# Trace-order scheduling of the attention and MLP jobs per token group, with the final stage for the last two units enabled again

A Trainium2 kernel in Tile, reviewed for correctness before it was run.

## The reference

~~~python
import numpy as np
import jax
import jax.numpy as jnp
def _softmax(x, axis=-1):
    return jax.nn.softmax(x, axis=axis)
def _gelu(x):
    return jax.nn.gelu(x, approximate=True)
def _silu(x):
    return jax.nn.silu(x)
def _sigmoid(x):
    return jax.nn.sigmoid(x)
def _layernorm(x, axis=-1, eps=1e-05):
    m = jnp.mean(x, axis=axis, keepdims=True)
    v = jnp.var(x, axis=axis, keepdims=True)
    return (x - m) / jnp.sqrt(v + eps)
def _scatter_add(tgt, idx, src, axis=0):
    return tgt.at[idx].add(src)
def _segment_sum(src, seg, n):
    return jax.ops.segment_sum(src, seg, n)
kernel_name = 'mk_cond_seq_d2_seqx_r4_2b03b8'
def setup_inputs(seed: int=0):
    np.random.seed(seed)
    _w = jnp.asarray
    def _rec_inputs():
        import jax
        import jax.numpy as jnp
        _rk = jax.random.key(seed)
        x = -0.0003929 + 0.9999 * jax.random.normal(jax.random.fold_in(_rk, 1), (32, 64, 512), jnp.float32)
        _lenS = 64 - jax.random.randint(jax.random.fold_in(_rk, 7), (32,), 0, max(1, 64 // 4) + 1, jnp.int32)
        _lenS2 = 64 - jax.random.randint(jax.random.fold_in(_rk, 8), (32,), 0, max(1, 64 // 4) + 1, jnp.int32)
        pos_BxS = jnp.broadcast_to(jnp.arange(64, dtype=jnp.int32), (32, 64))
        cond_2048 = 0.00782532 + 1.00527 * jax.random.normal(jax.random.fold_in(_rk, 12), (32, 512), jnp.float32)
        return (x, pos_BxS, cond_2048)
    x, pos_BxS, cond_2048 = _rec_inputs()
    def _L0_cond_setup():
        import jax, jax.numpy as jnp
        import numpy as np
        HIDDEN, NQ, NKV, HD, INTER = (512, 8, 1, 64, 2048)
        B, S = (4, 512)
        EPS = 1e-06
        ROPE_BASE = 10000.0
        def ada_rms(x, t, w, tw):
            n = x * jax.lax.rsqrt(jnp.mean(jnp.square(x), axis=-1, keepdims=True) + EPS)
            scale = t @ tw.T
            return n * (w * (1.0 + scale))[:, None, :]
        def apply_rope(x, pos_ids):
            half = HD // 2
            inv_freq = 1.0 / ROPE_BASE ** (jnp.arange(0, HD, 2, dtype=jnp.float32) / HD)
            ang = pos_ids.astype(jnp.float32)[:, :, None] * inv_freq
            cos = jnp.concatenate([jnp.cos(ang), jnp.cos(ang)], axis=-1)[:, None]
            sin = jnp.concatenate([jnp.sin(ang), jnp.sin(ang)], axis=-1)[:, None]
            x1, x2 = (x[..., :half], x[..., half:])
            rot = jnp.concatenate([-x2, x1], axis=-1)
            return x * cos + rot * sin
        key = jax.random.key(seed)
        ks = jax.random.split(key, 12)
        f32 = jnp.float32
        inp = {'x': jax.random.normal(ks[0], (B, S, HIDDEN), f32), 'pos_ids': jnp.broadcast_to(jnp.arange(S, dtype=jnp.int32), (B, S)), 'time_emb': jax.random.normal(ks[1], (B, HIDDEN), f32), 'ln1_w': jnp.ones((HIDDEN,), f32), 'ln1_tw': jax.random.normal(ks[2], (HIDDEN, HIDDEN), f32) * 0.02, 'ln2_w': jnp.ones((HIDDEN,), f32), 'ln2_tw': jax.random.normal(ks[3], (HIDDEN, HIDDEN), f32) * 0.02, 'Wq': jax.random.normal(ks[4], (NQ * HD, HIDDEN), f32) * 0.02, 'Wk': jax.random.normal(ks[5], (NKV * HD, HIDDEN), f32) * 0.02, 'Wv': jax.random.normal(ks[6], (NKV * HD, HIDDEN), f32) * 0.02, 'Wo': jax.random.normal(ks[7], (HIDDEN, NQ * HD), f32) * 0.02, 'Wg': jax.random.normal(ks[8], (INTER, HIDDEN), f32) * 0.02, 'Wu': jax.random.normal(ks[9], (INTER, HIDDEN), f32) * 0.02, 'Wd': jax.random.normal(ks[10], (HIDDEN, INTER), f32) * 0.02}
        return inp
    _L0_cond_all = _L0_cond_setup()
    _L0_cond_in = {k: v for k, v in _L0_cond_all.items() if k in ('ln1_w', 'ln1_tw', 'ln2_w', 'ln2_tw', 'Wq', 'Wk', 'Wv', 'Wo', 'Wg', 'Wu', 'Wd')}
    del _L0_cond_all
    def _L1_cond_setup():
        import jax, jax.numpy as jnp
        import numpy as np
        D_MODEL = 512
        N_HEADS = 16
        N_KV_HEADS = 4
        HEAD_DIM = D_MODEL // N_HEADS
        N_GROUPS = N_HEADS // N_KV_HEADS
        BLOCK_SIZE = 128
        WINDOW = 64
        GLOBAL_EVERY = 64
        LATENT = 128
        ROPE_THETA = 10000.0
        LN_EPS = 1e-05
        def _rope_tables(T, dtype):
            freqs = 1.0 / ROPE_THETA ** (jnp.arange(0, HEAD_DIM, 2, dtype=jnp.float32) / HEAD_DIM)
            emb = jnp.arange(T, dtype=jnp.float32)[:, None] * freqs[None, :]
            cos = jnp.concatenate([jnp.cos(emb), jnp.cos(emb)], axis=-1).astype(dtype)
            sin = jnp.concatenate([jnp.sin(emb), jnp.sin(emb)], axis=-1).astype(dtype)
            return (cos, sin)
        def _rotate_half(x):
            h = x.shape[-1] // 2
            return jnp.concatenate([-x[..., h:], x[..., :h]], axis=-1)
        def _sparse_mask(T):
            idx = jnp.arange(T)
            blk = idx // BLOCK_SIZE
            future_block = blk[None, :] > blk[:, None]
            outside_window = jnp.abs(idx[None, :] - idx[:, None]) > WINDOW
            global_visible = jnp.broadcast_to((idx % GLOBAL_EVERY == 0)[None, :], (T, T))
            return outside_window & ~global_visible | future_block
        key = jax.random.key(seed)
        ks = jax.random.split(key, 9)
        B, T = (2, 512)
        s = 0.02
        return {'x': jax.random.normal(ks[0], (B, T, D_MODEL), jnp.float32), 't_emb': jax.random.normal(ks[1], (B, D_MODEL), jnp.float32), 'W_ada': jax.random.normal(ks[2], (2 * D_MODEL, D_MODEL), jnp.float32) * s, 'b_ada': jnp.zeros((2 * D_MODEL,), jnp.float32), 'Wq': jax.random.normal(ks[3], (N_HEADS * HEAD_DIM, D_MODEL), jnp.float32) * s, 'Wkd': jax.random.normal(ks[4], (LATENT, D_MODEL), jnp.float32) * s, 'Wku': jax.random.normal(ks[5], (N_KV_HEADS * HEAD_DIM, LATENT), jnp.float32) * s, 'Wvu': jax.random.normal(ks[6], (N_KV_HEADS * HEAD_DIM, LATENT), jnp.float32) * s, 'Wo': jax.random.normal(ks[7], (D_MODEL, N_HEADS * HEAD_DIM), jnp.float32) * s}
    _L1_cond_all = _L1_cond_setup()
    _L1_cond_in = {k: v for k, v in _L1_cond_all.items() if k in ('W_ada', 'b_ada', 'Wq', 'Wkd', 'Wku', 'Wvu', 'Wo')}
    del _L1_cond_all
    return {'x': x, 'pos_BxS': pos_BxS, 'cond_2048': cond_2048, 'L0_cond_ln1_w': _L0_cond_in['ln1_w'], 'L0_cond_ln1_tw': _L0_cond_in['ln1_tw'], 'L0_cond_ln2_w': _L0_cond_in['ln2_w'], 'L0_cond_ln2_tw': _L0_cond_in['ln2_tw'], 'L0_cond_Wq': _L0_cond_in['Wq'], 'L0_cond_Wk': _L0_cond_in['Wk'], 'L0_cond_Wv': _L0_cond_in['Wv'], 'L0_cond_Wo': _L0_cond_in['Wo'], 'L0_cond_Wg': _L0_cond_in['Wg'], 'L0_cond_Wu': _L0_cond_in['Wu'], 'L0_cond_Wd': _L0_cond_in['Wd'], 'L1_cond_W_ada': _L1_cond_in['W_ada'], 'L1_cond_b_ada': _L1_cond_in['b_ada'], 'L1_cond_Wq': _L1_cond_in['Wq'], 'L1_cond_Wkd': _L1_cond_in['Wkd'], 'L1_cond_Wku': _L1_cond_in['Wku'], 'L1_cond_Wvu': _L1_cond_in['Wvu'], 'L1_cond_Wo': _L1_cond_in['Wo']}
def reference(x, pos_BxS, cond_2048, L0_cond_ln1_w, L0_cond_ln1_tw, L0_cond_ln2_w, L0_cond_ln2_tw, L0_cond_Wq, L0_cond_Wk, L0_cond_Wv, L0_cond_Wo, L0_cond_Wg, L0_cond_Wu, L0_cond_Wd, L1_cond_W_ada, L1_cond_b_ada, L1_cond_Wq, L1_cond_Wkd, L1_cond_Wku, L1_cond_Wvu, L1_cond_Wo):
    import jax
    import jax.numpy as jnp
    def _L0_cond_ref(x, pos_ids, time_emb, ln1_w, ln1_tw, ln2_w, ln2_tw, Wq, Wk, Wv, Wo, Wg, Wu, Wd):
        import jax, jax.numpy as jnp
        import numpy as np
        HIDDEN, NQ, NKV, HD, INTER = (512, 8, 1, 64, 2048)
        B, S = (4, 512)
        EPS = 1e-06
        ROPE_BASE = 10000.0
        def ada_rms(x, t, w, tw):
            n = x * jax.lax.rsqrt(jnp.mean(jnp.square(x), axis=-1, keepdims=True) + EPS)
            scale = t @ tw.T
            return n * (w * (1.0 + scale))[:, None, :]
        def apply_rope(x, pos_ids):
            half = HD // 2
            inv_freq = 1.0 / ROPE_BASE ** (jnp.arange(0, HD, 2, dtype=jnp.float32) / HD)
            ang = pos_ids.astype(jnp.float32)[:, :, None] * inv_freq
            cos = jnp.concatenate([jnp.cos(ang), jnp.cos(ang)], axis=-1)[:, None]
            sin = jnp.concatenate([jnp.sin(ang), jnp.sin(ang)], axis=-1)[:, None]
            x1, x2 = (x[..., :half], x[..., half:])
            rot = jnp.concatenate([-x2, x1], axis=-1)
            return x * cos + rot * sin
        b, s, _ = x.shape
        g = NQ // NKV
        res = x
        h = ada_rms(x, time_emb, ln1_w, ln1_tw)
        q = (h @ Wq.T).reshape(b, s, NQ, HD).transpose(0, 2, 1, 3)
        k = (h @ Wk.T).reshape(b, s, NKV, HD).transpose(0, 2, 1, 3)
        v = (h @ Wv.T).reshape(b, s, NKV, HD).transpose(0, 2, 1, 3)
        q = apply_rope(q, pos_ids)
        k = apply_rope(k, pos_ids)
        qg = q.reshape(b, NKV, g, s, HD)
        scores = jnp.einsum('bkgsd,bktd->bkgst', qg, k) / jnp.sqrt(jnp.float32(HD))
        attn = jax.nn.softmax(scores, axis=-1)
        ctx = jnp.einsum('bkgst,bktd->bkgsd', attn, v)
        ctx = ctx.reshape(b, NQ, s, HD).transpose(0, 2, 1, 3).reshape(b, s, NQ * HD)
        x = res + ctx @ Wo.T
        res = x
        h = ada_rms(x, time_emb, ln2_w, ln2_tw)
        mlp = jax.nn.silu(h @ Wg.T) * (h @ Wu.T) @ Wd.T
        return res + mlp
    def _L1_cond_ref(x, t_emb, W_ada, b_ada, Wq, Wkd, Wku, Wvu, Wo):
        import jax, jax.numpy as jnp
        import numpy as np
        D_MODEL = 512
        N_HEADS = 16
        N_KV_HEADS = 4
        HEAD_DIM = D_MODEL // N_HEADS
        N_GROUPS = N_HEADS // N_KV_HEADS
        BLOCK_SIZE = 128
        WINDOW = 64
        GLOBAL_EVERY = 64
        LATENT = 128
        ROPE_THETA = 10000.0
        LN_EPS = 1e-05
        def _rope_tables(T, dtype):
            freqs = 1.0 / ROPE_THETA ** (jnp.arange(0, HEAD_DIM, 2, dtype=jnp.float32) / HEAD_DIM)
            emb = jnp.arange(T, dtype=jnp.float32)[:, None] * freqs[None, :]
            cos = jnp.concatenate([jnp.cos(emb), jnp.cos(emb)], axis=-1).astype(dtype)
            sin = jnp.concatenate([jnp.sin(emb), jnp.sin(emb)], axis=-1).astype(dtype)
            return (cos, sin)
        def _rotate_half(x):
            h = x.shape[-1] // 2
            return jnp.concatenate([-x[..., h:], x[..., :h]], axis=-1)
        def _sparse_mask(T):
            idx = jnp.arange(T)
            blk = idx // BLOCK_SIZE
            future_block = blk[None, :] > blk[:, None]
            outside_window = jnp.abs(idx[None, :] - idx[:, None]) > WINDOW
            global_visible = jnp.broadcast_to((idx % GLOBAL_EVERY == 0)[None, :], (T, T))
            return outside_window & ~global_visible | future_block
        B, T, C = x.shape
        proj = t_emb @ W_ada.T + b_ada
        scale, shift = (proj[:, :C], proj[:, C:])
        mu = jnp.mean(x, axis=-1, keepdims=True)
        var = jnp.mean(jnp.square(x - mu), axis=-1, keepdims=True)
        h = (x - mu) * jax.lax.rsqrt(var + LN_EPS)
        h = h * (1.0 + scale[:, None, :]) + shift[:, None, :]
        q = (h @ Wq.T).reshape(B, T, N_HEADS, HEAD_DIM).transpose(0, 2, 1, 3)
        c_kv = h @ Wkd.T
        k = (c_kv @ Wku.T).reshape(B, T, N_KV_HEADS, HEAD_DIM).transpose(0, 2, 1, 3)
        v = (c_kv @ Wvu.T).reshape(B, T, N_KV_HEADS, HEAD_DIM).transpose(0, 2, 1, 3)
        cos, sin = _rope_tables(T, x.dtype)
        cos, sin = (cos[None, None], sin[None, None])
        q = q * cos + _rotate_half(q) * sin
        k = k * cos + _rotate_half(k) * sin
        k_exp = jnp.repeat(k, N_GROUPS, axis=1)
        v_exp = jnp.repeat(v, N_GROUPS, axis=1)
        mask = _sparse_mask(T)
        scores = jnp.einsum('bhtd,bhsd->bhts', q, k_exp) / jnp.sqrt(jnp.asarray(HEAD_DIM, x.dtype))
        scores = jnp.where(mask[None, None], jnp.asarray(-jnp.inf, x.dtype), scores)
        attn = jax.nn.softmax(scores, axis=-1)
        y = jnp.einsum('bhts,bhsd->bhtd', attn, v_exp)
        out = y.transpose(0, 2, 1, 3).reshape(B, T, C) @ Wo.T
        return x + out
    x = _L0_cond_ref(x, pos_BxS, cond_2048, L0_cond_ln1_w, L0_cond_ln1_tw, L0_cond_ln2_w, L0_cond_ln2_tw, L0_cond_Wq, L0_cond_Wk, L0_cond_Wv, L0_cond_Wo, L0_cond_Wg, L0_cond_Wu, L0_cond_Wd)
    x = _L1_cond_ref(x, cond_2048, L1_cond_W_ada, L1_cond_b_ada, L1_cond_Wq, L1_cond_Wkd, L1_cond_Wku, L1_cond_Wvu, L1_cond_Wo)
    return x
_drawn_inputs = setup_inputs
def setup_inputs(seed=0):
    import zlib
    import numpy as np
    out = dict(_drawn_inputs(seed))
    spreads = {'L0_cond_ln1_w': (1.0, 0.6), 'L0_cond_ln2_w': (1.0, 0.2), 'L1_cond_b_ada': (0.0, 0.8)}
    factors = {'L0_cond_ln1_tw': 4.042,
     'L0_cond_Wq': 6.386,
     'L0_cond_Wk': 6.358,
     'L1_cond_W_ada': 2.734,
     'L1_cond_Wq': 8.0,
     'L1_cond_Wku': 8.0}
    for name, (base, spread) in spreads.items():
        noise = np.random.default_rng([zlib.crc32(name.encode()), seed]).standard_normal(out[name].shape)
        drawn = base * np.exp(spread * noise) if base else spread * noise
        out[name] = jnp.asarray(drawn.astype(out[name].dtype))
    for name, factor in factors.items():
        out[name] = (out[name] * factor).astype(out[name].dtype)
    return out
~~~

## The kernel before

This version deadlocked:

~~~text
DeadlockException: Deadlock detected!
Tile h2_3_2794 (needed by I-2797, InstTensorTensor from kernel.py::274) is waiting for a slot of tag 'h2' of pool 'wk' (bufs=2); all of that tag's slots are held by h2_1_988, h2_2_1790.
Tile r_c2_2883 (needed by I-2884, InstActivation from kernel.py::259) is waiting for a slot of tag 'r' of pool 'wk' (bufs=2); all of that tag's slots are held by r_a7_2844, r_b6_2822.
Tile mw_52_3377 (needed by I-3378, InstDMACopy from kernel.py::136) is waiting for a slot of tag 'mw' of pool 'wk' (bufs=4); all of that tag's slots are held by mw_48_3175, mw_49_3250, mw_50_3302, mw_51_3319.
If the tiles on a line above must be live at the same time, raise bufs= for their tag or give some of them another tag.
  line 715, in kernel: with tile.TileContext(nc) as tc:
~~~

~~~python
from contextlib import ExitStack
import numpy as np
import concourse.bass as bass
import concourse.tile as tile
from concourse import mybir
from concourse._compat import with_exitstack
from concourse.masks import make_identity
F32 = mybir.dt.float32
I32 = mybir.dt.int32
AF = mybir.ActivationFunctionType
ALU = mybir.AluOpType
AX = mybir.AxisListType
PSUM = bass.MemoryType.PSUM
P = 128
B, S, D = 32, 64, 512
T = B * S
KC = D // P
UT = 256
US = UT // S
NU = T // UT
GT = 512
NG = T // GT
FF = 2048
NF = FF // P
HD0, HALF0 = 64, 32
HD1, HALF1 = 32, 16
NKV1 = 4
LAT = 128
EPS0, EPS1 = 1e-6, 1e-5
INV_FREQ0 = (
    1.0, 0.7498942, 0.56234133, 0.4216965, 0.31622776, 0.23713736,
    0.17782794, 0.13335215, 0.1, 0.074989416, 0.05623413, 0.04216965,
    0.03162278, 0.023713736, 0.017782794, 0.013335215, 0.01, 0.0074989423,
    0.0056234132, 0.004216965, 0.0031622779, 0.0023713738, 0.0017782794, 0.0013335214,
    0.001, 0.0007498942, 0.0005623413, 0.0004216965, 0.0003162278, 0.00023713738,
    0.00017782794, 0.00013335215,
)
TURN = (0.15911865234375, 3.628432750701904e-05, 6.4192136051133275e-09, 1.4247115856860781e-12)
ROUND = 12582912.0
TWO_PI = float(np.nextafter(np.float32(2 * np.pi), np.float32(0)))
C_COND, C_VECS, C_CS1, C_MASK, C_FREQ = 0, KC * B, KC * B + 16, KC * B + 16 + 2 * S, KC * B + 20 + 2 * S
C_ALL = C_FREQ + 1
class Job:
    def __init__(self, pieces, total=1.0, rank=0):
        self.pieces, self.total, self.rank = pieces, total, rank
        self.done, self.ready = 0.0, 0.0
class Order:
    def __init__(self):
        self.now = 0.0
    def run(self, jobs, until=None, width=99):
        waiting = [j for j in jobs if j.rank > 0]
        live = [j for j in jobs if j.rank <= 0]
        while True:
            while waiting and sum(j.rank > 0 for j in live) < width:
                live.append(waiting.pop(0))
            if not live or (until is not None and until not in live):
                return live + waiting
            able = [j for j in live if j.ready <= self.now] or [min(live, key=lambda j: j.ready)]
            job = min(able, key=lambda j: (max(j.rank, 0), j.done / j.total))
            self.now = max(self.now, job.ready)
            got = next(job.pieces, None)
            if got is None:
                live.remove(job)
                continue
            cost, latency = got
            self.now += cost
            job.done += cost
            job.ready = self.now + latency
@with_exitstack
def two_blocks(ctx: ExitStack, tc: tile.TileContext, a: dict, out: bass.AP):
    nc = tc.nc
    const = ctx.enter_context(tc.tile_pool(name="const", bufs=1))
    wk = ctx.enter_context(tc.tile_pool(name="wk", bufs=2))
    psum = ctx.enter_context(tc.tile_pool(name="psum", bufs=2, space=PSUM))
    BANKS = {"at": 2, "gu": 2, "acc": 4}
    def bank(tag, name):
        return psum.tile([P, 512], F32, tag=tag, name=name, bufs=BANKS[tag])
    homes = {"now": ("at",), "n": 0}
    def abank(name):
        tags = homes["now"]
        homes["n"] += 1
        return bank(tags[homes["n"] % len(tags)], name)
    def fixed(tag, shape, dtype=F32):
        return const.tile(shape, dtype, tag=tag, name=tag)
    def work(tag, shape, name, bufs=2):
        return wk.tile(shape, F32, tag=tag, name=name, bufs=bufs)
    ident = fixed("ident", [P, P])
    make_identity(nc, ident)
    ones = fixed("ones", [P, P])
    nc.gpsimd.memset(ones, 1.0 / D)
    spread = fixed("spread", [P, US, P])
    nc.gpsimd.memset(spread, 0.0)
    for q in range(US):
        rows = slice(q * HALF0, (q + 1) * HALF0)
        block = ident[rows, rows].unsqueeze(1).to_broadcast([HALF0, 4, HALF0])
        nc.gpsimd.tensor_copy(spread[rows, q].rearrange("p (q f) -> p q f", f=HALF0), block)
    sign_of = fixed("sign_of", [P, 1])
    nc.vector.memset(sign_of[:64], 1.0)
    nc.vector.memset(sign_of[64:], -1.0)
    eps0 = fixed("eps0", [P, 1])
    nc.gpsimd.memset(eps0, EPS0)
    eps1 = fixed("eps1", [P, 1])
    nc.gpsimd.memset(eps1, EPS1)
    small = fixed("small", [P, C_ALL])
    nc.sync.dma_start(small, a["small"])
    condT = small[:, C_COND:C_VECS].rearrange("p (k b) -> p k b", b=B)
    vecs = small[:, C_VECS:C_CS1]
    cs1 = small[:, C_CS1:C_MASK].rearrange("p (w s) -> p w s", s=S)
    kmask = small[:, C_MASK:C_FREQ]
    freq = small[:, C_FREQ:C_ALL]
    kblk0 = [fixed(f"kblk0{i}", [P, US, 2, S]) for i in range(2)]
    vblk0 = [fixed(f"vblk0{i}", [P, US, 2, S]) for i in range(2)]
    vblk1 = [fixed(f"vblk1{i}", [P, US, 2, 2 * HD1]) for i in range(2)]
    s0a = fixed("s0a", [P, KC, B])
    s0b = fixed("s0b", [P, KC, B])
    s1 = fixed("s1", [P, KC, B])
    t1 = fixed("t1", [P, KC, B])
    angle = fixed("angle", [P, 2, NU * S])
    wqkv = fixed("wqkv", [P, KC, 640])
    wo0 = fixed("wo0", [P, KC, D])
    wq1 = fixed("wq1", [P, KC, D])
    wkd = fixed("wkd", [P, KC, LAT])
    wkv1 = fixed("wkv1", [P, 2, P])
    wo1 = fixed("wo1", [P, KC, D])
    x_units = {}
    XB = NU - 1
    def load_x(u):
        xt = work("x", [P, KC, UT], f"x_{u}", XB)
        nc.sync.dma_start(xt, a["x"][u])
        x_units[u] = xt
    MW = 4
    chunks = {}
    def load_chunks(upto):
        for j in range(len(chunks), min(upto, NG * NF)):
            t = work("mw", [P, 3, 512], f"mw_{j}", MW)
            nc.sync.dma_start(t, a["wmlp"][j % NF])
            chunks[j] = t
    mods = []
    def load_mod(i):
        if i < 2:
            t = work("h2", [P, KC, D], f"mod_{i}", 2)
            nc.sync.dma_start(t, a["mod"][i])
            mods.append([t[:, :, c * P : (c + 1) * P] for c in range(KC)])
            return
        mods.append([])
        for j in range(2):
            t = work("mw", [P, KC, D // 2], f"mod_{i}_{j}", MW)
            nc.sync.dma_start(t, a["mod"][i][:, :, j * 256 : (j + 1) * 256])
            mods[i] += [t[:, :, c * P : (c + 1) * P] for c in range(2)]
    load_mod(0)
    load_x(0)
    posi = work("pT", [P, GT], "posi", 3).bitcast(I32)
    nc.sync.dma_start(posi, a["pos"])
    nc.sync.dma_start(wqkv, a["wqkv"])
    load_x(1)
    load_mod(1)
    nc.sync.dma_start(wo0, a["wo0"])
    load_mod(2)
    load_mod(3)
    load_x(2)
    load_x(3)
    def modulation(i):
        dst = (s0a, s0b, s1, t1)[i]
        ps = abank(f"ps_mod{i}")
        for k in range(KC):
            for c in range(KC):
                nc.tensor.matmul(
                    ps[c * B : (c + 1) * B, :P],
                    condT[:, k, :],
                    mods[i][c][:, k, :],
                    start=(k == 0),
                    stop=(k == KC - 1),
                )
        rows = work("latT", [P, UT], f"rows_{i}", 1)[:, :P]
        nc.vector.tensor_copy(rows, ps[:, :P])
        yield 1.2, 0.5
        pt = abank(f"pt_mod{i}")
        nc.tensor.transpose(pt[:, :P], rows, ident)
        got = pt[:, :P].rearrange("p (c b) -> p c b", b=B)
        v = vecs[:, KC * i : KC * (i + 1)].unsqueeze(2).to_broadcast([P, KC, B])
        if i < 2:
            nc.vector.scalar_tensor_tensor(dst, got, 1.0, v, ALU.add, ALU.mult)
        elif i == 2:
            nc.vector.scalar_tensor_tensor(dst, got, 1.0, v, ALU.add, ALU.add)
        else:
            nc.vector.tensor_tensor(dst, got, v, ALU.add)
        yield 0.1, 0.0
    def angles(u0, u1):
        cols = slice(u0 * S, u1 * S)
        def room(tag, name, bufs):
            return work(tag, [P, 512], f"{name}_{u0}", bufs)[:, : (u1 - u0) * S]
        posf, sign = room("u", "posf", 2), room("v", "sign", 2)
        ang, lo, hi, prod = (room("p", n, 4) for n in ("ang", "lo", "hi", "prod"))
        acc, rnd = angle[:, 0, cols], angle[:, 1, cols]
        nc.vector.tensor_copy(posf, posi[:, cols])
        nc.vector.tensor_scalar(sign, posf, 0.0, None, ALU.is_ge)
        nc.vector.tensor_scalar(sign, sign, 2.0, -1.0, ALU.mult, ALU.add)
        nc.vector.tensor_tensor(posf, posf, sign, ALU.mult)
        nc.vector.tensor_scalar(ang, posf, freq, None, ALU.mult)
        nc.vector.scalar_tensor_tensor(lo, ang, 4097.0, ang, ALU.mult, ALU.subtract)
        nc.vector.scalar_tensor_tensor(hi, ang, 4097.0, lo, ALU.mult, ALU.subtract)
        nc.vector.tensor_tensor(lo, ang, hi, ALU.subtract)
        def fraction(dst, src):
            nc.vector.tensor_scalar(rnd, src, ROUND, ROUND, ALU.add, ALU.subtract)
            nc.vector.tensor_tensor(dst, src, rnd, ALU.subtract)
        first = True
        for piece, turn in ((hi, 0), (hi, 1), (lo, 0), (hi, 2), (lo, 1)):
            nc.vector.tensor_scalar(prod, piece, TURN[turn], None, ALU.mult)
            if first:
                fraction(acc, prod)
                first = False
            else:
                fraction(prod, prod)
                nc.vector.tensor_tensor(acc, acc, prod, ALU.add)
        nc.vector.scalar_tensor_tensor(acc, lo, TURN[2], acc, ALU.mult, ALU.add)
        nc.vector.scalar_tensor_tensor(acc, ang, TURN[3], acc, ALU.mult, ALU.add)
        fraction(prod, acc)
        nc.vector.tensor_scalar(lo, prod, 0.25, None, ALU.add)
        fraction(hi, lo)
        nc.scalar.activation(acc, hi, AF.Sin, scale=TWO_PI)
        nc.scalar.activation(rnd, prod, AF.Sin, scale=TWO_PI)
        nc.vector.tensor_tensor(rnd, rnd, sign, ALU.mult)
    def tables(u, r):
        ps = abank(f"tab_{u}").rearrange("p (i b s) -> p i b s", i=2, s=S)
        for b in range(US):
            nc.tensor.matmul(
                ps[:, :, b], spread[:, b], angle[:, :, u * S : (u + 1) * S], start=True, stop=True
            )
        cs = work("cs", [P, 2, UT], f"cs_{u}", 2)
        cos, sin = cs[:, 0], cs[:, 1]
        ps = ps.rearrange("p i b s -> p i (b s)")
        nc.vector.tensor_tensor(cos, ps[:, 0], r, ALU.mult)
        nc.vector.scalar_tensor_tensor(sin, ps[:, 1], sign_of, r, ALU.mult, ALU.mult)
        return cos, sin
    def per_seq(s, u):
        return s[:, :, US * u : US * (u + 1)].unsqueeze(3).to_broadcast([P, KC, US, S])
    def by_seq(ap):
        return ap.rearrange("p c (b s) -> p c b s", s=S)
    def all_chunks(row):
        return row.unsqueeze(1).to_broadcast([P, KC, UT])
    RING = {"h": 4, "p": 4, "pT": 3, "sq": 1, "latT": 1, "kr": 1}
    def space(room, tag, columns, name):
        if room is not None and tag in room:
            return room[tag].pop(0)[:, :columns]
        return work(tag, [P, columns], f"{name}", RING.get(tag, 2))
    def mean_of(t, lean, name):
        if lean:
            ps = abank(name)
            for k in range(KC):
                nc.tensor.matmul(ps[:, :UT], ones, t[:, k], start=(k == 0), stop=(k == KC - 1))
        else:
            nc.gpsimd.tensor_tensor(t[:, 0:2], t[:, 0:2], t[:, 2:4], ALU.add)
            nc.gpsimd.tensor_tensor(t[:, 0], t[:, 0], t[:, 1], ALU.add)
            yield 0.0, 3.5
            ps = abank(name)
            nc.tensor.matmul(ps[:, :UT], ones, t[:, 0], start=True, stop=True)
        return ps[:, :UT]
    def inverse_root(mean, eps, r):
        nc.scalar.activation(r, mean, AF.Sqrt, bias=eps)
        nc.vector.reciprocal(r, r)
    def rms(u, s, h, lean, name):
        x = x_units[u]
        sq = work("h" if lean else "sq", [P, KC, UT], f"sq_{name}", 4 if lean else 1)
        nc.scalar.activation(sq, x, AF.Square)
        if lean:
            c = KC // 2
            for e, part in ((nc.vector, slice(0, c)), (nc.gpsimd, slice(c, KC))):
                to = h[:, part].rearrange("p c (b s) -> p c b s", s=S)
                of = x[:, part].rearrange("p c (b s) -> p c b s", s=S)
                by = s[:, part, US * u : US * (u + 1)].unsqueeze(3).to_broadcast([P, c, US, S])
                e.tensor_tensor(to, of, by, ALU.mult)
            yield 0.0, 1.5
        else:
            nc.gpsimd.tensor_tensor(by_seq(h), by_seq(x), per_seq(s, u), ALU.mult)
        ps = yield from mean_of(sq, lean, f"ms_{name}")
        r = work("r", [P, UT], f"r_{name}", 2)
        inverse_root(ps, eps0, r)
        return r
    def project(ps, w, cols, h):
        for k in range(KC):
            nc.tensor.matmul(ps, w[:, k, cols], h[:, k, :], start=(k == 0), stop=(k == KC - 1))
    def rotate(dst, src, cos, sin, shape, name, room=None):
        rows = dst.shape[0]
        half = rows // 2
        lo, hi = slice(0, half), slice(half, rows)
        u, v = (space(room, tag, 512, f"{tag}_{name}") for tag in "uv")
        def cut(t, r):
            t = t[r, : shape[1] * shape[2]]
            return t.rearrange("p (c t) -> p c t", t=shape[2])
        every = slice(0, rows)
        nc.vector.tensor_tensor(cut(u, every), src[every], cos, ALU.mult)
        nc.vector.tensor_tensor(cut(v, lo), src[hi], sin[hi], ALU.mult)
        nc.vector.tensor_tensor(cut(v, hi), src[lo], sin[lo], ALU.mult)
        nc.gpsimd.tensor_tensor(dst, cut(u, every), cut(v, every), ALU.add)
    def softmax(sc, scale, name, p):
        heads = [P, 8, S]
        s3 = sc.rearrange("p (h k) -> p h k", k=S)
        mx = work("mx", [P, 8], f"mx_{name}", 3)
        nc.vector.tensor_reduce(mx, s3, AX.X, ALU.max)
        p3 = p.rearrange("p (h k) -> p h k", k=S)
        nc.vector.tensor_tensor(p3, s3, mx.unsqueeze(2).to_broadcast(heads), ALU.subtract)
        nc.scalar.activation(p, p, AF.Exp, scale=scale)
        sm = work("sm", [P, 8], f"sm_{name}", 3)
        nc.vector.tensor_reduce(sm, p3, AX.X, ALU.add)
        nc.vector.reciprocal(sm, sm)
        nc.gpsimd.tensor_tensor(p3, p3, sm.unsqueeze(2).to_broadcast(heads), ALU.mult)
        return p
    def turned(p, name, pT):
        pp = abank(f"pp_{name}").rearrange("p (c t) -> p c t", c=KC)
        for c in range(KC):
            nc.tensor.transpose(pp[:, c, :], p[:, c * P : (c + 1) * P], ident)
        nc.scalar.copy(pT, pp.rearrange("p c t -> p (c t)"))
        return pT
    def output(u, cT, w, name, last=False):
        x = x_units[u]
        for h in range(2):
            po = abank(f"po_{name}_{h}").rearrange("p (c t) -> p c t", c=2)
            for c in range(2):
                o = 2 * h + c
                project(po[:, c], w, slice(o * P, (o + 1) * P), cT)
            part = slice(2 * h, 2 * h + 2)
            nc.vector.tensor_tensor(x[:, part], x[:, part], po, ALU.add)
            if last:
                nc.sync.dma_start(out[u][:, part], x[:, part])
            yield 3.4, 0.0
    h2s = {}
    def attention0(u, lean=False, early=None):
        g = u // 2
        half = slice((u % 2) * UT, (u % 2 + 1) * UT)
        kb, vb = kblk0[u % 2], vblk0[u % 2]
        h = work("h", [P, KC, UT], f"h0_{u}", 4)
        norm = rms(u, s0a, h, lean, f"a{u}")
        yield next(norm)
        if early:
            early()
        r = yield from norm
        cos, sin = tables(u, r)
        yield 1.0, 0.0
        qT = work("qT", [P, KC, UT], f"qT0_{u}", 2)
        def query(i):
            q = abank(f"q0_{u}_{i}").rearrange("p (c t) -> p c t", c=2)
            for c in range(2):
                project(q[:, c], wqkv, slice((2 * i + c) * P, (2 * i + c + 1) * P), h)
            two = [P, 2, UT]
            rotate(
                qT[:, 2 * i : 2 * i + 2],
                q,
                cos.unsqueeze(1).to_broadcast(two),
                sin.unsqueeze(1).to_broadcast(two),
                two,
                f"q0_{u}_{i}",
            )
        query(0)
        yield 3.4, 0.0
        kv = abank(f"kv0_{u}")
        project(kv[:, :UT], wqkv, slice(D, D + P), h)
        ku = work("u", [P, 512], f"ku_{u}")[:HD0, :UT]
        kw = work("v", [P, 512], f"kw_{u}")[:HD0, :UT]
        a_, b_ = slice(0, HALF0), slice(HALF0, HD0)
        nc.vector.tensor_tensor(ku, kv[:HD0, :UT], cos[:HD0], ALU.mult)
        nc.vector.tensor_tensor(kw[a_], kv[b_, :UT], sin[HD0 : HD0 + HALF0], ALU.mult)
        nc.vector.tensor_tensor(kw[b_], kv[a_, :UT], sin[a_], ALU.mult)
        vT = work("vT", [P, US, 2, S], f"vT_{u}", 1)
        twice = [HD0, US, 2, S]
        nc.vector.tensor_tensor(
            vT[HD0:],
            kv[HD0:, :UT].rearrange("p (b s) -> p b s", s=S).unsqueeze(2).to_broadcast(twice),
            r[HD0:].rearrange("p (b s) -> p b s", s=S).unsqueeze(2).to_broadcast(twice),
            ALU.mult,
        )
        for i, part in enumerate((a_, b_)):
            for hh in range(2):
                to = slice((2 * i + hh) * HALF0, (2 * i + hh + 1) * HALF0)
                ins = [t[part].rearrange("p (b s) -> p b s", s=S) for t in (ku, kw)]
                nc.vector.tensor_tensor(kb[to, :, hh, :], *ins, ALU.add)
        yield 1.7, 0.0
        query(1)
        yield 3.4, 0.0
        vt = abank(f"vt_{u}").rearrange("p (b d) -> p b d", d=P)
        for b in range(US):
            nc.tensor.transpose(vt[:, b, :HD0], vT[HD0:, b].rearrange("p r s -> p (r s)"), ident[HD0:, HD0:])
        for i in range(2):
            rows = slice(i * S, (i + 1) * S)
            nc.scalar.copy(vb[rows, :, i, :], vt[rows, :, :HD0])
        yield 0.3, 4.5
        ps = []
        for t in range(2):
            sc = abank(f"sc0_{u}_{t}")
            for c in range(KC):
                for b in range(2):
                    rows = slice(b * S, (b + 1) * S)
                    cols = slice((2 * t + b) * S, (2 * t + b + 1) * S)
                    nc.tensor.matmul(
                        sc[rows, c * P : (c + 1) * P],
                        qT[:, c, cols],
                        kb[:, 2 * t + b].rearrange("p h k -> p (h k)"),
                        start=True,
                        stop=True,
                    )
            ps.append(softmax(sc, HD0**-0.5, f"0_{u}_{t}", space(None, "p", 512, f"p0_{u}_{t}")))
            yield 1.0, 5.0 * t
        cT = work("h", [P, KC, UT], f"cT0_{u}", 4)
        for t in range(2):
            pT = turned(ps[t], f"0_{u}_{t}", space(None, "pT", 512, f"pT0_{u}_{t}")).rearrange("p (c t) -> p c t", c=KC)
            yield 0.5, 1.2
            cx = abank(f"cx0_{u}_{t}").rearrange("p (b c s) -> p b c s", b=2, c=KC)
            for b in range(2):
                nc.tensor.matmul(
                    cx[:, b],
                    vb[:, 2 * t + b].rearrange("p r d -> p (r d)"),
                    pT[:, :, b * S : (b + 1) * S],
                    start=True,
                    stop=True,
                )
            to = cT[:, :, t * P : (t + 1) * P].rearrange("p c (b s) -> p b c s", s=S)
            for b in range(2):
                nc.scalar.copy(to[:, b], cx[:, b])
            yield 0.9, 1.5 * t
        yield from output(u, cT, wo0, f"0_{u}")
        if u % 2 == 0:
            h2s[g] = work("h2", [P, KC, GT], f"h2_{g}", 2)
        h = h2s[g][:, :, half]
        r = yield from rms(u, s0b, h, lean, f"b{u}")
        nc.vector.tensor_tensor(h, h, all_chunks(r), ALU.mult)
        yield 0.43, 0.0
    def attention1(u, room=None):
        vb = room["vb"] if room else vblk1[u % 2]
        x = x_units[u]
        lean = room is not None and "h" in room
        def tile4(tag, name):
            return space(room, tag, KC * UT, name).rearrange("p (c t) -> p c t", t=UT)
        h = tile4("h", f"h1_{u}")
        if lean:
            mean = yield from mean_of(x, True, f"mean_{u}")
        else:
            sums = tile4("sq", f"sum_{u}")
            nc.gpsimd.tensor_tensor(sums[:, 0:2], x[:, 0:2], x[:, 2:4], ALU.add)
            nc.gpsimd.tensor_tensor(sums[:, 0], sums[:, 0], sums[:, 1], ALU.add)
            yield 0.0, 3.5
            mean = abank(f"mean_{u}")[:, :UT]
            nc.tensor.matmul(mean, ones, sums[:, 0], start=True, stop=True)
        nc.vector.tensor_tensor(h, x, all_chunks(mean), ALU.subtract)
        sq = tile4("sq", f"sq1_{u}")
        nc.scalar.activation(sq, h, AF.Square)
        nc.gpsimd.tensor_tensor(by_seq(h), by_seq(h), per_seq(s1, u), ALU.mult)
        yield 0.43, 3.0
        var = yield from mean_of(sq, lean, f"var_{u}")
        r = space(room, "r", UT, f"r_c{u}")
        inverse_root(var, eps1, r)
        nc.vector.tensor_tensor(h, h, all_chunks(r), ALU.mult)
        nc.gpsimd.tensor_tensor(by_seq(h), by_seq(h), per_seq(t1, u), ALU.add)
        yield 0.43, 5.5
        lat = abank(f"lat_{u}")
        project(lat[:, :UT], wkd, slice(0, LAT), h)
        latT = space(room, "latT", UT, f"latT_{u}")
        nc.scalar.copy(latT, lat[:, :UT])
        yield 1.7, 0.0
        qT = tile4("qT", f"qT1_{u}")
        cos, sin = cs1[:, 0, :], cs1[:, 1, :]
        def query(i):
            q = abank(f"q1_{u}_{i}")
            for c in range(2):
                project(q[:, c * UT : (c + 1) * UT], wq1, slice((2 * i + c) * P, (2 * i + c + 1) * P), h)
            many = [P, 2 * US, S]
            rotate(
                qT[:, 2 * i : 2 * i + 2].rearrange("p c (b s) -> p (c b) s", s=S),
                q.rearrange("p (c s) -> p c s", s=S),
                cos.unsqueeze(1).to_broadcast(many),
                sin.unsqueeze(1).to_broadcast(many),
                many,
                f"q1_{u}_{i}",
                room,
            )
        query(0)
        yield 3.4, 0.0
        kv = abank(f"kv1_{u}")
        nc.tensor.matmul(kv[:, :UT], wkv1[:, 0], latT, start=True, stop=True)
        for t in range(2):
            nc.tensor.matmul(
                kv[:, UT + t * P : UT + (t + 1) * P], latT[:, t * P : (t + 1) * P], wkv1[:, 1], start=True, stop=True
            )
        kr = space(room, "kr", UT, f"kr_{u}").rearrange("p (b s) -> p b s", s=S)
        few = [P, US, S]
        rotate(
            kr,
            kv[:, :UT].rearrange("p (b s) -> p b s", s=S),
            cos.unsqueeze(1).to_broadcast(few),
            sin.unsqueeze(1).to_broadcast(few),
            few,
            f"k1_{u}",
            room,
        )
        kb = space(room, "kb1", KC * UT, f"kb1_{u}").rearrange("p (b g s) -> p b g s", b=US, g=NKV1)
        wide = [P, US, NKV1, S]
        mask = kmask.unsqueeze(1).unsqueeze(3).to_broadcast(wide)
        nc.gpsimd.tensor_tensor(kb, kr.unsqueeze(2).to_broadcast(wide), mask, ALU.mult)
        for t in range(2):
            for b in range(2):
                v = kv[b * S : (b + 1) * S, UT + t * P : UT + (t + 1) * P]
                v = v.rearrange("p (m r d) -> p m r d", m=2, r=2)
                for r in range(2):
                    nc.scalar.copy(
                        vb[r * S : (r + 1) * S, 2 * t + b, :, r * HD1 : (r + 1) * HD1], v[:, :, r, :]
                    )
        yield 0.9, 0.0
        query(1)
        yield 3.4, 4.5
        cT = tile4("h", f"cT1_{u}")
        def scores(t, h_):
            sc = abank(f"sc1_{u}_{t}_{h_}")
            for j in range(2):
                for b in range(2):
                    cols = slice((2 * t + b) * S, (2 * t + b + 1) * S)
                    nc.tensor.matmul(
                        sc[b * S : (b + 1) * S, j * 256 : (j + 1) * 256],
                        qT[:, 2 * h_ + j, cols],
                        kb[:, 2 * t + b].rearrange("p g k -> p (g k)"),
                        start=True,
                        stop=True,
                    )
            name = f"1_{u}_{t}_{h_}"
            return softmax(sc, HD1**-0.5, name, space(room, "p", 512, f"p{name}"))
        def context(t, ps):
            pTs = []
            for h_ in range(2):
                name = f"1_{u}_{t}_{h_}"
                pT = turned(ps[h_], name, space(room, "pT", 512, f"pT{name}"))
                pTs.append(pT.rearrange("p (j m t) -> p j m t", j=2, m=2))
                yield 0.5, 1.2 * h_
            cx = abank(f"cx1_{u}_{t}").rearrange("p (b c s) -> p b c s", b=2, c=KC)
            for h_ in range(2):
                for b in range(2):
                    for m in range(2):
                        nc.tensor.matmul(
                            cx[m * S : (m + 1) * S, b, 2 * h_ : 2 * h_ + 2, :],
                            vb[:, 2 * t + b, m, :],
                            pTs[h_][:, :, m, b * S : (b + 1) * S],
                            start=True,
                            stop=True,
                        )
            to = cT[:, :, t * P : (t + 1) * P].rearrange("p c (b s) -> p b c s", s=S)
            for b in range(2):
                nc.scalar.copy(to[:, b], cx[:, b])
            yield 1.0, 1.5 * t
        ps = []
        for t in range(2):
            for h_ in range(2):
                ps.append(scores(t, h_))
                yield 1.0, 0.0 if lean and not t else 5.0 * h_
            if not lean:
                yield from context(t, ps[-2:])
        if lean:
            yield from context(0, ps[:2])
            yield from context(1, ps[2:])
        yield from output(u, cT, wo1, f"1_{u}", True)
    def mlp(g):
        h = h2s[g]
        accs = [bank("acc", f"down_{g}_{c}") for c in range(KC)]
        def down(f, act):
            w = chunks[g * NF + f][:, 2]
            for c in range(KC):
                nc.tensor.matmul(accs[c], w[:, c * P : (c + 1) * P], act, start=(f == 0), stop=(f == NF - 1))
            load_chunks(g * NF + f + 1 + MW)
        before = None
        for f in range(NF):
            w = chunks[g * NF + f]
            gate, up = bank("gu", f"gate_{g}_{f}"), bank("gu", f"up_{g}_{f}")
            for ps, i in ((gate, 0), (up, 1)):
                for k in range(KC):
                    nc.tensor.matmul(
                        ps, w[:, i, k * P : (k + 1) * P], h[:, k, :], start=(k == 0), stop=(k == KC - 1)
                    )
                if i == 0:
                    sg = work("sg", [P, GT], f"sg_{g}_{f}", 2)
                    nc.scalar.activation(sg, gate, AF.Silu)
                yield 3.4, 0.0
            act = work("act", [P, GT], f"act_{g}_{f}", 3)
            nc.vector.tensor_tensor(act, sg, up, ALU.mult)
            if before is not None:
                down(*before)
                yield 3.4, 0.0
            before = f, act
        down(*before)
        for i in range(2):
            x = x_units[2 * g + i]
            for c in range(KC):
                nc.vector.tensor_tensor(x[:, c], x[:, c], accs[c][:, i * UT : (i + 1) * UT], ALU.add)
        yield 3.4, 0.0
    A0, A1, M = 21.0, 24.0, 164.0
    order = Order()
    def first(u, rank=0):
        return Job(attention0(u), A0, rank)
    def second(u, rank=0):
        return Job(attention1(u), A1, rank)
    def other_mods():
        for i in range(1, 4):
            yield from modulation(i)
    def after(*jobs):
        for j in jobs:
            yield from j
    def early():
        angles(0, 2)
        for z in (kblk0[0], vblk0[0], kblk0[1], vblk0[1], *vblk1):
            nc.gpsimd.memset(z, 0.0)
    everywhere = ("at", "gu", "acc", "acc")
    homes["now"] = everywhere
    for _ in modulation(0):
        pass
    head = [Job(attention0(u, True, early if u == 0 else None), A0, 1 + u) for u in range(2)]
    rest = order.run([*head, Job(other_mods(), 5.4, 3)], until=head[0])
    load_chunks(MW)
    for w, key in ((wq1, "wq1"), (wkd, "wkd"), (wkv1, "wkv1"), (wo1, "wo1")):
        nc.sync.dma_start(w, a[key])
    for u in range(4, XB):
        load_x(u)
    def pair(g):
        for u in (2 * g, 2 * g + 1):
            yield from attention0(u, early=(lambda: angles(u, u + 2)) if u % 2 == 0 else None)
    pairs = [Job(pair(g), 2 * A0, 4) for g in range(1, NG)]
    rest = order.run([*rest, pairs[0]], until=head[1], width=2)
    homes["now"] = ("at",)
    for g in range(NG):
        if g == 2:
            load_x(7)
        now = Job(mlp(g), M)
        jobs = [*rest, now]
        if g + 1 < NG:
            if g:
                jobs.append(pairs[g])
            pairs[g].rank = 0
        if g == 1:
            jobs.append(Job(attention1(0), A1))
        elif g == 2:
            jobs.append(Job(after(attention1(1), attention1(2)), 2 * A1))
        elif g == 3:
            chain = after(attention1(3), attention1(4), attention1(5, {"vb": vblk1[1]}))
            jobs.append(Job(chain, 2.5 * A1))
        rest = order.run(jobs, until=now)
    homes["now"] = everywhere
    def own(i, vb):
        big = [work("mw", [P, 1536], f"own_mw{i}_{j}", MW) for j in range(2)]
        eight = work("h2", [P, 2048], f"own_h2{i}", 2)
        sq = big[1][:, :1024]
        u, v = big[1][:, 1024:], work("act", [P, 512], f"own_v{i}", 3)
        return {
            "vb": vb,
            "h": [big[0][:, :1024], sq],
            "sq": [sq],
            "latT": [big[0][:, 1024:1280]],
            "kr": [big[0][:, 1280:]],
            "u": [u] * 3,
            "v": [v] * 3,
            "p": [eight[:, j * 512 : (j + 1) * 512] for j in range(4)],
            "pT": [u, v] * 2,
        }
    nc.gpsimd.memset(vblk0[0], 0.0)
    rooms = [own(0, vblk1[0]), own(1, vblk0[0])]
    for tag, ring, cols in (("qT", "h", 1024), ("kb1", "h", 1024), ("r", "sg", UT)):
        rooms[1][tag] = [work(ring, [P, cols], f"own_{tag}", RING.get(ring, 2))]
    order.run([*rest]); return
    order.run([ *(Job(attention1(6 + i, room), A1, 1 + i) for i, room in enumerate(rooms))])
def _lay(w):
    return np.ascontiguousarray(w.T.reshape(-1, P, w.shape[0]).transpose(1, 0, 2))
def _column(v):
    return v.reshape(-1, P).T
def kernel(**inputs):
    import concourse.bacc as bacc
    from concourse.bass_utils import run_bass_kernel_spmd as run
    i = {k: np.asarray(v) for k, v in inputs.items()}
    wq0 = i["L0_cond_Wq"].reshape(4, 2, 2, HALF0, D).transpose(0, 2, 1, 3, 4).reshape(D, D)
    wq1 = i["L1_cond_Wq"].reshape(NKV1, 4, 2, HALF1, D).transpose(1, 2, 0, 3, 4).reshape(D, D)
    wku = i["L1_cond_Wku"].reshape(NKV1, 2, HALF1, LAT).transpose(1, 0, 2, 3).reshape(P, LAT)
    wo1 = i["L1_cond_Wo"].reshape(D, NKV1, 4, HD1).transpose(0, 2, 1, 3).reshape(D, D)
    f1 = 1.0 / 10000.0 ** (np.arange(0, HD1, 2) / HD1)
    e1 = f1[np.arange(P) % HALF1][:, None] * np.arange(S)[None, :]
    sign = np.where(np.arange(P) < 64, 1.0, -1.0)[:, None]
    cs1 = np.concatenate([np.cos(e1), sign * np.sin(e1)], 1).astype(np.float32)
    mask = (np.arange(P)[:, None] % 64 // HALF1 == np.arange(NKV1)).astype(np.float32)
    freq = np.tile(np.array(INV_FREQ0, np.float32), 4)[:, None]
    lay_mod = np.concatenate([_lay(i[k]) for k in ("L0_cond_ln1_tw", "L0_cond_ln2_tw", "L1_cond_W_ada")], 2)
    by_unit = i["x"].reshape(NU, UT, KC, P).transpose(0, 3, 2, 1)
    wg, wu = (_lay(i[k]).reshape(P, KC, NF, P).transpose(2, 0, 1, 3) for k in ("L0_cond_Wg", "L0_cond_Wu"))
    wd = i["L0_cond_Wd"].T.reshape(NF, P, D)
    arrays = {
        "x": np.ascontiguousarray(by_unit),
        "pos": np.repeat(i["pos_BxS"].reshape(NU, US, S).transpose(1, 0, 2).reshape(US, 1, GT), HALF0, 1).reshape(P, GT),
        "small": np.concatenate(
            [
                _lay(i["cond_2048"]).reshape(P, KC * B),
                _column(i["L0_cond_ln1_w"]),
                _column(i["L0_cond_ln2_w"]),
                _column(i["L1_cond_b_ada"]),
                cs1,
                mask,
                freq,
            ],
            1,
        ),
        "mod": np.ascontiguousarray(lay_mod.reshape(P, KC, 4, D).transpose(2, 0, 1, 3)),
        "wqkv": _lay(np.concatenate([wq0, i["L0_cond_Wk"], i["L0_cond_Wv"]], 0)),
        "wo0": _lay(i["L0_cond_Wo"]),
        "wmlp": np.stack([wg.reshape(NF, P, 512), wu.reshape(NF, P, 512), wd], 2),
        "wq1": _lay(wq1),
        "wkd": _lay(i["L1_cond_Wkd"]),
        "wkv1": np.stack([wku.T, i["L1_cond_Wvu"].T], 1),
        "wo1": _lay(wo1),
    }
    arrays = {k: np.ascontiguousarray(v) for k, v in arrays.items()}
    nc = bacc.Bacc("TRN2", target_bir_lowering=False, num_devices=1)
    aps = {
        k: nc.dram_tensor(f"in_{k}", v.shape, mybir.dt.from_np(v.dtype), kind="ExternalInput").ap()
        for k, v in arrays.items()
    }
    out = nc.dram_tensor("out_x", (NU, P, KC, UT), F32, kind="ExternalOutput").ap()
    with tile.TileContext(nc) as tc:
        two_blocks(tc, aps, out)
    r = run(nc, [{f"in_{k}": v for k, v in arrays.items()}], core_ids=[0])
    return r.results[0]["out_x"].transpose(0, 3, 2, 1).reshape(B, S, D)
~~~

## The change

The kernel emits its instructions through a small cost-model scheduler, `Order.run`, which interleaves MLP pieces with attention pieces of other units. `until` now takes several jobs, so each pass over a group ends only when its MLP and the next group's layer-0 attention have both been emitted. The layer-0 cost estimate `A0` rises to 24 so that attention keeps pace with the MLP. The last two units' layer-1 attention then runs in buffers the finished MLP no longer needs.

~~~diff
--- before.py
+++ after.py
@@ -46,15 +46,15 @@
         self.done, self.ready = 0.0, 0.0
 class Order:
     def __init__(self):
         self.now = 0.0
-    def run(self, jobs, until=None, width=99):
+    def run(self, jobs, until=(), width=99):
         waiting = [j for j in jobs if j.rank > 0]
         live = [j for j in jobs if j.rank <= 0]
         while True:
             while waiting and sum(j.rank > 0 for j in live) < width:
                 live.append(waiting.pop(0))
-            if not live or (until is not None and until not in live):
+            if not live or (until and not any(j in live + waiting for j in until)):
                 return live + waiting
             able = [j for j in live if j.ready <= self.now] or [min(live, key=lambda j: j.ready)]
             job = min(able, key=lambda j: (max(j.rank, 0), j.done / j.total))
             self.now = max(self.now, job.ready)
@@ -585,9 +585,9 @@
             x = x_units[2 * g + i]
             for c in range(KC):
                 nc.vector.tensor_tensor(x[:, c], x[:, c], accs[c][:, i * UT : (i + 1) * UT], ALU.add)
         yield 3.4, 0.0
-    A0, A1, M = 21.0, 24.0, 164.0
+    A0, A1, M = 24.0, 24.0, 164.0
     order = Order()
     def first(u, rank=0):
         return Job(attention0(u), A0, rank)
     def second(u, rank=0):
@@ -606,9 +606,9 @@
     homes["now"] = everywhere
     for _ in modulation(0):
         pass
     head = [Job(attention0(u, True, early if u == 0 else None), A0, 1 + u) for u in range(2)]
-    rest = order.run([*head, Job(other_mods(), 5.4, 3)], until=head[0])
+    rest = order.run([*head, Job(other_mods(), 5.4, 3)], until=(head[0],))
     load_chunks(MW)
     for w, key in ((wq1, "wq1"), (wkd, "wkd"), (wkv1, "wkv1"), (wo1, "wo1")):
         nc.sync.dma_start(w, a[key])
     for u in range(4, XB):
@@ -616,9 +616,9 @@
     def pair(g):
         for u in (2 * g, 2 * g + 1):
             yield from attention0(u, early=(lambda: angles(u, u + 2)) if u % 2 == 0 else None)
     pairs = [Job(pair(g), 2 * A0, 4) for g in range(1, NG)]
-    rest = order.run([*rest, pairs[0]], until=head[1], width=2)
+    rest = order.run([*rest, pairs[0]], until=(head[1],), width=2)
     homes["now"] = ("at",)
     for g in range(NG):
         if g == 2:
             load_x(7)
@@ -634,9 +634,9 @@
             jobs.append(Job(after(attention1(1), attention1(2)), 2 * A1))
         elif g == 3:
             chain = after(attention1(3), attention1(4), attention1(5, {"vb": vblk1[1]}))
             jobs.append(Job(chain, 2.5 * A1))
-        rest = order.run(jobs, until=now)
+        rest = order.run(jobs, until=(now, *pairs[g : g + 1]))
     homes["now"] = everywhere
     def own(i, vb):
         big = [work("mw", [P, 1536], f"own_mw{i}_{j}", MW) for j in range(2)]
         eight = work("h2", [P, 2048], f"own_h2{i}", 2)
@@ -656,10 +656,9 @@
     nc.gpsimd.memset(vblk0[0], 0.0)
     rooms = [own(0, vblk1[0]), own(1, vblk0[0])]
     for tag, ring, cols in (("qT", "h", 1024), ("kb1", "h", 1024), ("r", "sg", UT)):
         rooms[1][tag] = [work(ring, [P, cols], f"own_{tag}", RING.get(ring, 2))]
-    order.run([*rest]); return
-    order.run([ *(Job(attention1(6 + i, room), A1, 1 + i) for i, room in enumerate(rooms))])
+    order.run([*rest, *(Job(attention1(6 + i, room), A1, 1 + i) for i, room in enumerate(rooms))])
 def _lay(w):
     return np.ascontiguousarray(w.T.reshape(-1, P, w.shape[0]).transpose(1, 0, 2))
 def _column(v):
     return v.reshape(-1, P).T
~~~

## The check

The check is the build for the chip, then a run in the instruction-level simulator with its race detector on. The run must end, and the outputs must be finite and agree with the reference within bounds. The ways it can end:

A. it passes
B. a data race: two accesses to the same memory (SBUF, PSUM or DRAM) that nothing orders, a PSUM bank conflict among them
C. a semaphore race: a wait that different increments can meet, or an increment or clear that is not ordered with a wait and can change what the wait sees
D. deadlock or hang: instructions wait on each other for ever, whether the build finds the cycle, the simulator stops, or the run times out
E. NaN or inf turns up in an output or on the way
F. wrong values: finite, but they differ from the reference by more than the check allows
G. a read of memory that was never written or still holds another tile's data, or an access out of bounds
H. the build refuses the kernel: no space, an operand or instruction that the hardware rules do not allow, or a check of the builder such as low-precision accumulation
I. the chip stops the program with an error

## The review, before the run

**Cause of the old deadlock.** One non-lean `attention0` costs 21.83, so a pair costs 43.66. With a total of 42 the pair's ratio passes 1, while `mlp` stops at 163.2/164 = 0.995. The pair's tail, which writes the second half of `h2`, was therefore emitted after the next MLP that reads it. Now the total is 48 and the ratio peaks at 0.91. `until=(now, *pairs[g : g + 1])` also forces the pair out before the next `mlp` begins. For g = 3 the slice is empty, which is right.

**Criterion.** In straight code like this kernel's, if live tiles per tag never exceed `bufs` in trace order, slots cannot deadlock. No PSUM bank is live across a yield.

**Head and g = 0.** Ranks differ in the head, so `A0` changes nothing there. At g = 0 only one attention stream runs.

**g = 1 and g = 2, the least trusted place.** An `attention0` stream (A) and an `attention1` stream (B) share rings.
- `sq` (1 buffer): at relative time 3.4, A writes its `sq` and B writes `sums` at once, both ready at 6.9. That is two live in one slot. At 10.2 both have ratio 0. A stands earlier in `jobs`, so its `ms` matmul comes before B's `mean` in the `at` order. B only waits. The reverse order would be a cycle. Later uses do not overlap: at g = 2, A holds `sq` at about 118–132 and B at 140–155.
- `pT` (3): `posi` holds one until `angles(6, 8)`. At g = 1, B's pairs of `pT` fall near 123–133 and 160–170, and A's near 66–76 and 174–184, so at most two are needed. At g = 2 A has one and B two near 72–77, and `posi` is already free.
- `p` (4): `angles` takes all four, but runs at 10.2, when no softmax tile is live. At g = 2 A and B reach exactly four near 64.
- `qT` (2), `r` (2), `kb1` (2), `h` (4): never exceeded.
- `h2` (2): `h2_3` is first written at g = 2, after all of `mlp(1)` has been emitted.
- `x` (7): `x_7` needs `x_0`, whose last output DMA is emitted within g = 1.
- `mw` (4): `load_chunks` asks for chunk f+4 just after `down(f)`.

Finished `attention1` generators stay in `rest` with ratio 1.044; they emit nothing.

**Final stage.** After g = 3 the chain has emitted unit 5 up to its second query, so `qT` and `kb1` each hold one tile and unit 6 takes the second. Unit 7 takes two `h` slots and one `sg`. The four `own_mw`, two `own_h2` and two `own_v` tiles fit their rings once `mlp(3)` ends. List lengths match the pops: `h` 2, `sq` 1, `u` and `v` 3, `p` 4, `pT` 4. `cT` reuses the `sq` region after the variance matmul, inside one tile that Tile tracks. `vblk0[0]` has the `vblk1` shape (2·32 = 64) and is cleared after unit 6's layer-0 reads.

**Values.** Head permutations in `wq0`, `wq1`, `wku` and `wo1` agree with the block-diagonal K and V. The rotation signs are right. `r` folds into cos, sin and V. With 64 tokens the reference mask hides nothing. Each `attention1` follows its MLP.

**Space and hardware rules.** SBUF comes to about 205.5 KiB against the roughly 208 usable that the Trainium skill's SBUF page gives. GpSimd never touches PSUM. The modulation's four open accumulation groups lie in separate 32-row quadrants, which the skill's PSUM page calls independent. Other groups sharing a bank run one after another.

**Residual risk.** The lean `attention1` path was not traced by the stubbed version, and the interleaving rests on hand simulation.

A 0.79, B 0.02, C 0.01, D 0.09, E 0.01, F 0.04, G 0.01, H 0.02, I 0.01

Forecast: A

## The result

The version passed the check. It also gave the right result on a Trainium2 chip.

## Why

The riskiest place is the emission order around the `h2` ring (`bufs=2`). One non-lean `attention0` yields costs that sum to 21.83, so `pair(g)` costs 43.66. The last emission of a pair happens when its `done` is 43.23. That emission is the second `rms` of the odd unit, then `nc.vector.tensor_tensor(h, h, all_chunks(r), ALU.mult)`.

`Order.run` picks by `(max(j.rank, 0), j.done / j.total)`. `mlp` yields no latency, so it is always able, and its ratio ends at 163.2/164 = 0.995.

In the earlier version the total was 42, so the pair stood at 1.029 before its tail and was never chosen while an `mlp` lived. By that count the tails fell into the closing `order.run([*rest])`.

The deadlock message fits this. In code order the allocation of `h2_1` comes first, then the first write of `h2_3`, then `r_c2`, then `mw_52`, and the tail that last touches `h2_1` comes after them all.
- `h2_3` waited for `h2_1`, which the tail still needed.
- The tail needs an `r` tile that comes after `r_c2` in its tag.
- `r_c2` waited for slots held by `r_a7` and `r_b6`, and the last reader of `r_b6` multiplies into `h2_3`.
- `mw_52` is only a consequence. Chunk 48 (3·16 + 0) belongs to `mlp(3)`, which reads `h2_3`.

More slots would not have been a real cure. The MLP was emitted before the write of half its own input (that remedy was not run).

Now the total is 48, so the tail is chosen at 0.90. In addition `until=(now, *pairs[g : g + 1])` keeps the pass alive until the next group's pair is exhausted. The program text therefore places both halves of `h2` before the MLP that reads them, and Tile derives the dependences from that text. Either edit alone seems enough by the arithmetic; neither was run alone.

**`sq`, one buffer.** When a group-1 or group-2 pass begins, the pair and an `attention1` each write a `sq` tile before the matmul that last reads either one is emitted. The pair's `ms` matmul comes first in the `at` order because `jobs.append(pairs[g])` stands before the `attention1` append. The pair's tile is first in `sq` for the same reason, so the two orders agree. Were the pair's tile first in `sq` but `mean` first in `at`, `mean` would wait for `sums`, `sums` would wait for the pair's `sq`, and that tile's reader would wait for its turn in `at`. That would be a cycle (not run). Swapping the two appends would not by itself make it, since that turns both orders round.

**`x`, seven buffers.** `load_x(7)` is emitted at the start of group 2 and needs a slot freed. The last emission of `attention1(0)` comes at 21.66/24 = 0.90, so it falls inside the group-1 pass.

**Attention banks.** Each `at` bank is filled and drained between two yields, so in emission order no `at` bank stays open while another job's piece is emitted.

**The last two units.** `own` takes four `mw`, two `h2` and two `act` tiles after `mlp(3)` has been emitted. `nc.gpsimd.memset(vblk0[0], 0.0)` comes after all layer-0 reads of `vblk0[0]`, because pair 3 ended in group 2. The earlier version returned before it emitted these units' layer-1 attention, so its build says nothing about this stage.

The evidence does not settle how close the other rings come to their limits.

## On a chip

A simulator pass leaves open whether the silicon keeps the four accumulation groups that `modulation` holds open in one PSUM bank apart. The Trainium skill's PSUM page supports this, since it gives the cleared region as bank times 32-partition quadrant and each group writes its own 32 rows. The version also gave the right result on a Trainium2 chip, which settles it for that run only.

## The review in hindsight

The forecast was right. The deciding step was pricing one `attention0` at 21.83 and comparing "With a total of 42 the pair's ratio passes 1" with the MLP's 0.995. That explains the old failure and shows why 48 and the longer `until` remove it. The slot criterion and the `sq` order were then checked against the order of `jobs`.

There is one real flaw. "No PSUM bank is live across a yield" is too broad. In `mlp`, the bank `up` is filled before a yield and read by `nc.vector.tensor_tensor(act, sg, up, ALU.mult)` after it, and the four `acc` banks live from the first `down` to the end of the generator. The claim holds for the `at` banks. The MLP is safe for another reason: within the group loop `homes["now"] = ("at",)` keeps attention out of `gu` and `acc`.

The review also did not follow the old cycle through the `r` tag.

## What to carry to other kernels

When a cost model decides the order in which instructions are emitted, add up the real costs of each job and compare them with its declared total. A job whose ratio before its tail passes the final ratio of an always-ready job of the same rank loses its tail until the other ends. Make the end of a pass depend on every job whose output the next pass reads, not only on the longest one. Where a deadlock message names several tags, put the waiters and holders in code order first, since the cause may be a late emission and not a ring that is too small.
